# A change to a kernel

A Trainium2 kernel in raw Bass. Each change is traced through the code before it is run; then its result is given, and at the end why.

## The inputs

From the reference program:

~~~python
kernel_name = 'mk_gnn_resnorm_d1_gnn_r8_6c7342'
_drawn_inputs = setup_inputs
def setup_inputs(seed: int=0):
    np.random.seed(seed)
    _w = jnp.asarray
    def _rec_inputs():
        import jax
        import jax.numpy as jnp
        _gk = jax.random.key(seed)
        x = -0.0005121 + 1.001 * jax.random.normal(jax.random.fold_in(_gk, 1), (12500, 64), jnp.float32)
        _s = jax.random.randint(jax.random.fold_in(_gk, 2), (100000,), 0, 12500, jnp.int32)
        _d = jax.random.randint(jax.random.fold_in(_gk, 3), (100000,), 0, 12500, jnp.int32)
        _loop = jnp.arange(12500, dtype=jnp.int32)
        src = jnp.concatenate([_s, _d, _loop])
        dst = jnp.concatenate([_d, _s, _loop])
        _o = jnp.argsort(dst, stable=True)
        src = src[_o]
        dst = dst[_o]
        edge_attr_32 = 0.000216709 + 1.00012 * jax.random.normal(jax.random.fold_in(_gk, 12), (212500, 32), jnp.float32)
        return (x, src, dst, edge_attr_32)
    x, src, dst, edge_attr_32 = _rec_inputs()
    def _L0_gnn_setup():
        import jax, jax.numpy as jnp
        import numpy as np
        N_NODES = 6250
        N_EDGES = 100000
        D_NODE = 64
        D_EDGE = 32
        D_HID = 128
        def _mlp(x, W1, b1, W2, b2):
            return jax.nn.relu(x @ W1 + b1) @ W2 + b2
        key = jax.random.key(seed)
        ks = jax.random.split(key, 12)
        inp = {'nodes': jax.random.normal(ks[0], (N_NODES, D_NODE), dtype=jnp.float32), 'row': jax.random.randint(ks[1], (N_EDGES,), 0, N_NODES, dtype=jnp.int32), 'col': jax.random.randint(ks[2], (N_EDGES,), 0, N_NODES, dtype=jnp.int32), 'edge_features': jax.random.normal(ks[3], (N_EDGES, D_EDGE), dtype=jnp.float32)}
        d_in_msg = 2 * D_NODE + D_EDGE
        inp['mW1'] = jax.random.normal(ks[4], (d_in_msg, D_HID), dtype=jnp.float32) / np.sqrt(d_in_msg)
        inp['mb1'] = jnp.zeros((D_HID,), dtype=jnp.float32)
        inp['mW2'] = jax.random.normal(ks[5], (D_HID, D_NODE), dtype=jnp.float32) / np.sqrt(D_HID)
        inp['mb2'] = jnp.zeros((D_NODE,), dtype=jnp.float32)
        d_in_upd = 2 * D_NODE
        inp['uW1'] = jax.random.normal(ks[6], (d_in_upd, D_HID), dtype=jnp.float32) / np.sqrt(d_in_upd)
        inp['ub1'] = jnp.zeros((D_HID,), dtype=jnp.float32)
        inp['uW2'] = jax.random.normal(ks[7], (D_HID, D_NODE), dtype=jnp.float32) / np.sqrt(D_HID)
        inp['ub2'] = jnp.zeros((D_NODE,), dtype=jnp.float32)
        return inp
    _L0_gnn_all = _L0_gnn_setup()
    _L0_gnn_in = {k: v for k, v in _L0_gnn_all.items() if k in ('mW1', 'mb1', 'mW2', 'mb2', 'uW1', 'ub1', 'uW2', 'ub2')}
    del _L0_gnn_all
    return {'x': x, 'src': src, 'dst': dst, 'edge_attr_32': edge_attr_32, 'L0_gnn_mW1': _L0_gnn_in['mW1'], 'L0_gnn_mb1': _L0_gnn_in['mb1'], 'L0_gnn_mW2': _L0_gnn_in['mW2'], 'L0_gnn_mb2': _L0_gnn_in['mb2'], 'L0_gnn_uW1': _L0_gnn_in['uW1'], 'L0_gnn_ub1': _L0_gnn_in['ub1'], 'L0_gnn_uW2': _L0_gnn_in['uW2'], 'L0_gnn_ub2': _L0_gnn_in['ub2']}
def setup_inputs(seed=0):
    import zlib
    import numpy as np
    out = dict(_drawn_inputs(seed))
    spreads = {'L0_gnn_mb1': (0.0, 0.1),
     'L0_gnn_mb2': (0.0, 0.1),
     'L0_gnn_ub1': (0.0, 0.437),
     'L0_gnn_ub2': (0.0, 0.358)}
    factors = {}
    for name, (base, spread) in spreads.items():
        noise = np.random.default_rng([zlib.crc32(name.encode()), seed]).standard_normal(out[name].shape)
        drawn = base * np.exp(spread * noise) if base else spread * noise
        out[name] = jnp.asarray(drawn.astype(out[name].dtype))
    for name, factor in factors.items():
        out[name] = (out[name] * factor).astype(out[name].dtype)
    return out
~~~

## The kernel

This version passes the check below. Parts that the changes do not touch are left out, as marked.

~~~python
from contextlib import ExitStack
import concourse.bass as bass
from concourse import mybir
F32 = mybir.dt.float32
I32 = mybir.dt.int32
ALU = mybir.AluOpType
ACT = mybir.ActivationFunctionType
AX_X = mybir.AxisListType.X
P = 128
N, E = 12500, 212500
D, DE, H = 64, 32, 128
EPS = 1e-5
TILES = 4
GE = TILES * P
PT = 2 * TILES
PW = PT * P
NG = -(-E // GE)
PAIRS = -(-E // PW)
SLOTS = 4
ITERS = PAIRS // SLOTS
LAST_PAIR = PAIRS - 1
LAST_COUNT = E - LAST_PAIR * PW
TAIL = LAST_COUNT - GE
ET = -(-E // P)
WIN = P - DE
WMAX = N - WIN
NC = 256
NP = NC // 2
CHUNKS = N // NC
LAST = (N - CHUNKS * NC) // 2
LAG = 6
ENDS = CHUNKS + 1 - (ITERS - LAG)
NEAR_END = PAIRS - 3
XC = PT * P
XN = N // XC
XLAST = (N - XN * XC) // 4
XL = 2
TABLE = [(q, P if q < XN else XLAST) for q in range(XN + 1)]
RAW = 5
FIRST = RAW + 1
PREP = 3
DFIRST = 6 * SLOTS
SI, SR = LAST_PAIR // 3, 3
ZEROS_ACT = (1, 3)
ZEROS_DVE = (0, 2, 4, 5, 6)
Q_FITS = 7
Q_WEIGHTS = 8
Q_DST = 4
Q_PAIRS = 9
X_AFTER = {1: 4, 3: 5, 5: 6}
CLEAR = 4096
AHEAD, UPD, Y, CENTER, SQUARES, SCALE, STORE, PUT = -1, 0, 1, 2, 3, 4, 5, 6
STAGES = ((AHEAD, UPD), (Y,), (CENTER, SQUARES), (SCALE, PUT))
GR = H + 1
SUM_ROWS = -(-(N + P) // P) * P
assert SLOTS < RAW < 2 * SLOTS and sorted(ZEROS_ACT + ZEROS_DVE) == list(range(-(-(XN + 1) // XL)))
assert PAIRS == SLOTS * ITERS == SI * SR + 1 and 0 < TAIL < P and LAST <= NP == P and len(STAGES) == SLOTS
assert N == 2 * (CHUNKS * NP + LAST) and N == 4 * (XN * 2 * P + XLAST) and ENDS == 3
def gnn_kernel(nc, x, xT, srcT, dst, dstT, edgeT, mW1, mb1, mW2T, mb2, uW1, ub1, uW2, ub2, out):
    table_src = nc.dram_tensor("table_src", (N, H), F32, kind="Internal").ap()
    table_dst = nc.dram_tensor("table_dst", (N, H), F32, kind="Internal").ap()
    sums_d = nc.dram_tensor("sums_d", (SUM_ROWS, GR), F32, kind="Internal").ap()
    with ExitStack() as ctx:
        def sb(name, shape, dt=F32):
            return ctx.enter_context(nc.sbuf_tensor(name, shape, dt))
        def pb(name, shape):
            return ctx.enter_context(nc.psum_tensor(name, shape, F32))
        def sem(name):
            return ctx.enter_context(nc.semaphore(name))
# ... lines 70 to 75 left out
        idx = sb("idx", [P, SLOTS, PT], I32)
# ... lines 77 to 82 left out
        xwin = sb("xwin", [D + 1, SLOTS, WIN])
# ... lines 84 to 88 left out
        iota = sb("iota", [P, WIN])
        ones = sb("ones", [P, P])
        w_src = sb("w_src", [P, H])
        w_dst = sb("w_dst", [D + 1, H])
        mw2t = sb("mw2t", [D, H])
        mb2c = sb("mb2c", [D, D + 1])
        uw1b = sb("uw1b", [D, H])
        w_agg = sb("w_agg", [H, H])
        w_x = sb("w_x", [D + 1, H])
        ub1c = sb("ub1c", [H, 1])
        uw2 = sb("uw2", [H, D])
        ub2r = sb("ub2r", [1, D])
# ... lines 101 to 134 left out
        g_col_b = lhs[:, 0, GE:GE + P]
        g_spare, g_dcol, g_again, g_to = (deg[:, i:i + 1] for i in range(4))
        mb1b = onehot[:, 0, 0:H]
        g_isrc, g_idst, g_iout = (idx[:, 0, i:i + 1] for i in range(3))
        ps_pre = [pb(f"ps_pre{i}", [P, PW]) for i in range(2)]
        ps_sum = [pb(f"ps_sum{i}", [P, GE]) for i in range(2)]
        ps_win = pb("ps_win", [P, GE])
        ps_node = pb("ps_node", [P, GE])
        ps_turn = [ps_pre[1], ps_node]
        ps_ends = [ps_node[:, :], ps_pre[0][:, 0:GE], ps_pre[0][:, GE:PW]]
        weights_in = sem("weights_in")
        mb1_in = sem("mb1_in")
        node_w_in = sem("node_w_in")
        edge_w_in = sem("edge_w_in")
        w_dst_in = sem("w_dst_in")
# ... lines 150 to 170 left out
        idx_rest_in = sem("idx_rest_in")
        idx_made = sem("idx_made")
# ... lines 173 to 189 left out
        added = sem("added")
# ... lines 191 to 222 left out
        block = ctx.enter_context(nc.Block())
        def after(eng, s, value):
            if not isinstance(value, int) or value > 0:
                eng.wait_ge(s, value)
        def let(eng):
            eng.sem_inc(passed, 1)
        def cols(start, count):
            return slice(start, start + count) if isinstance(start, int) else bass.ds(start, count)
        def pair(it, k, back=0):
            it, k = it + (k - back) // SLOTS, (k - back) % SLOTS
            p = it * SLOTS + k
            return None if isinstance(p, int) and not 0 <= p < PAIRS else (p, it, k)
        def is_last(p):
            return isinstance(p, int) and p == LAST_PAIR
        def hot(k, j, m):
            return onehot[0:m, k, j * WIN:(j + 1) * WIN]
        def parts(p):
            return ((0, TILES, P), (TILES, 1, TAIL)) if is_last(p) else ((0, PT, P),)
        def tiles_of(p):
            return [(first + j, m) for first, t, m in parts(p) for j in range(t)]
        def count_of(p):
            return LAST_COUNT if is_last(p) else PW
        def steps_for_pre(p):
            return 0 if isinstance(p, int) and p < 0 else p + 2 if is_raw(p) else p
        def steps_for_sum(p):
            return 0 if isinstance(p, int) and p < 0 else p + 3
        def steps_for_window(p):
            return p - 2
        def pairs(eng, step, node, tail):
            for it in range(2):
                for k in range(SLOTS):
                    step(it, k)
            with eng.Fori(2, LAG) as it:
                for k in range(SLOTS):
                    step(it, k)
            def both(it, c):
                for k in range(SLOTS):
                    step(it, k)
                    for stage in STAGES[k]:
                        node(c, stage, NP)
            with eng.Fori(LAG, ITERS - 1) as it:
                both(it, it - LAG)
            def end(i, stage):
                c = ITERS - LAG + i
                node(c, stage, NP if c < CHUNKS else LAST, i)
            for i in range(ENDS):
                if i:
                    end(i, AHEAD)
            both(ITERS - 1, ITERS - 1 - LAG)
            end(0, AHEAD)
            end(0, UPD)
            tail(0)
            end(0, Y)
            end(0, CENTER)
            tail(1)
            end(1, UPD)
            end(0, SQUARES)
            tail(2)
            end(1, Y)
            end(0, SCALE)
            end(0, PUT)
            tail(3)
            end(1, CENTER)
            end(1, SQUARES)
            tail(4)
            end(2, UPD)
            end(1, SCALE)
            end(2, Y)
            end(1, PUT)
            end(2, CENTER)
            end(2, SQUARES)
            end(2, SCALE)
            end(2, PUT)
        def is_raw(p):
            return isinstance(p, int) and p < RAW
        def raw(r, j):
            return hid[:, r, j * D:(j + 1) * D] if r < SLOTS else raw_x[:, r - SLOTS, j, :]
        def got(it, k, t):
            first = (RAW + (k - RAW) % SLOTS) // SLOTS
            return (it - first) * (16 * PT) + 16 * t
        def src_by_tile(p, k, j, m):
            ap = idx_all[0:m, p * PT + j:p * PT + j + 1] if isinstance(p, int) else idx[0:m, k, j:j + 1]
            return bass.IndirectOffsetOnAxis(ap=ap, axis=0)
        HALVES = (slice(0, DFIRST * PT), slice(DFIRST * PT, NG * TILES))
        def free(c, slot):
            return c - slot if isinstance(c, int) else c
        def all_nodes(eng, node):
            for k in range(UPD, STORE + 1):
                node(0, k, NP)
            with eng.Fori(1, CHUNKS) as c:
                for k in range(UPD, STORE + 1):
                    node(c, k, NP)
            for k in range(UPD, STORE + 1):
                node(CHUNKS, k, LAST)
        def tiles(eng, tile):
            tile(0, P)
            with eng.Fori(1, ET - 1) as t:
                tile(t, P)
            tile(ET - 1, E - (ET - 1) * P)
        def blocks(eng, part):
            part(0, P)
            with eng.Fori(1, N // P) as b:
                part(b, P)
            part(N // P, N % P)
        def stored(eng, phase):
            for k in range(SLOTS):
                eng.wait_ge(rows_stored[phase][k], 16 * sum(q % SLOTS == k for q, _ in TABLE))
        def load_x(eng, i):
            at = slice(i * XL * XC, min((i + 1) * XL * XC, N))
            eng.dma_start(xdeg[0:D, at], xT[:, at]).then_inc(x_in[i], 16)
        def store_rows(eng, phase, q, m):
            eng.wait_ge(rows_out[phase], q + 1)
            if m == P:
                to = (table_src, table_dst)[phase][q * XC:(q + 1) * XC, :].rearrange("(j p) h -> p j h", j=PT)
                of = rows[phase][:, q % SLOTS, :].rearrange("p (j h) -> p j h", j=PT)
            else:
                to = (table_src, table_dst)[phase][q * XC:q * XC + 4 * m, :].rearrange("(p j) h -> p (j h)", j=4)
                of = rows[phase][0:m, q % SLOTS, 0:4 * H]
            eng.dma_start(to, of).then_inc(rows_stored[phase][q % SLOTS], 16)
        @block.sync
        def _(sp):
            def load_dst(half):
                at = HALVES[half]
                sp.dma_start(dst_i[:, at], dstT[:, at]).then_inc(dst_in[half], 16)
            def load_pair(p, it, k):
                count = count_of(p)
                after(sp, pe_steps, steps_for_pre(p - SLOTS))
                sp.dma_start(lhs[WIN:P, k, 0:count], edgeT[:, cols(p * PW, count)]).then_inc(edge_in[k], 16)
                here = dst[cols(p * PW, count)].rearrange("(a n) -> a n", a=1)
                sp.dma_start(dst_t[0:WIN, k, 0:count], here.broadcast_to([WIN, count])).then_inc(dst_b_in[k], 16)
            def load_window(p, it, k):
                if isinstance(p, int) and SLOTS <= p < SLOTS + PREP:
                    sp.wait_ge(first_wins, 1)
                elif not (isinstance(p, int) and p < SLOTS):
                    sp.wait_ge(pe_steps, steps_for_window(p - SLOTS))
                start = sp.value_load(start_i[0:1, cols(p, 1)], min_val=0, max_val=WMAX)
                sp.dma_start(xwin[0:D, k, :], xT[:, bass.ds(start, WIN)]).then_inc(win_in[k], 16)
            sp.dma_start(idx_all[:, 0:FIRST * PT], srcT[:, 0:FIRST * PT]).then_inc(idx_first_in, 16)
            load_x(sp, 0)
            whole = SI // 16 * 16
            by_three = dst[0:SI * SR * PW].rearrange("(p r n) -> p r n", p=SI, r=SR)
            sp.dma_start(dst_s[0:whole, :, :], by_three[0:whole, :, :]).then_inc(stats_in, 16)
            sp.dma_start(dst_s[whole:SI, :, :], by_three[whole:SI, :, :]).then_inc(stats_in, 16)
            sp.dma_start(dst_x[:, :], dst[E - LAST_COUNT:E].rearrange("(a n) -> a n", a=1)).then_inc(stats_in, 16)
            load_x(sp, 1)
            edge_w = mW1[2 * D:, :].rearrange("p (a h) -> p a h", a=1).broadcast_to([DE, SLOTS, H])
            small = [(rhs[WIN:P, :, :], edge_w, edge_w_in)] + [(to, a, node_w_in) for to, a in (
                (mw2t[:, :], mW2T), (mb2c[:, D:D + 1], mb2), (uw1b[:, :], uW1[D:, :]), (w_x[0:D, :], uW1[0:D, :]),
                (ub1c[:, :], ub1), (uw2[:, :], uW2), (ub2r[:, :], ub2))]
            for q, m in TABLE:
                store_rows(sp, 0, q, m)
                if q == Q_DST:
                    load_dst(0)
                    sp.dma_start(w_dst[0:D, :], mW1[D:2 * D, :]).then_inc(w_dst_in, 16)
                    sp.dma_start(w_dst[D:D + 1, :], mb1).then_inc(w_dst_in, 16)
                if q == Q_PAIRS:
                    sp.wait_ge(starts_ready, 1)
                    for p in range(PREP):
                        load_pair(p, 0, p)
                        load_window(p, 0, p)
                    load_window(PREP, 0, PREP)
                    sp.dma_start(idx_all[:, FIRST * PT:], srcT[:, FIRST * PT:]).then_inc(idx_rest_in, 16)
                if q < len(small):
                    sp.dma_start(small[q][0], small[q][1]).then_inc(small[q][2], 16)
            sp.wait_ge(fits_ready, 1)
            fit = sp.value_load(fits[0:1, 0:1], min_val=0, max_val=1)
            def step(it, k):
                if isinstance(it, int) and (it, k) == (0, 1):
                    load_dst(1)
                if pair(it, k, -SLOTS):
                    load_window(*pair(it, k, -SLOTS))
                if pair(it, k, -PREP):
                    load_pair(*pair(it, k, -PREP))
            def node(c, k, m, i=0):
                if k in (STORE, AHEAD):
                    if i == 0:
                        after(sp, y_made, free(c, i))
                    sp.dma_start(xrow[0:m, i, :, :], x[cols(c * NC, 2 * m), :].rearrange("(p j) f -> p j f", j=2)).then_inc(xrow_in[i], 16)
            with sp.If(fit == 1):
                pairs(sp, step, node, lambda i: None)
                for i in range(ENDS):
                    sp.wait_ge(out_stored[i], 16 if i else 16 * (ITERS - LAG + 1))
            with sp.Else():
                for p in range(PREP):
                    sp.wait_ge(edge_in[p], 16)
                    sp.wait_ge(dst_b_in[p], 16)
                    sp.wait_ge(win_in[p], 16)
                sp.wait_ge(win_in[PREP], 16)
                sp.wait_ge(idx_rest_in, 16)
                sp.wait_ge(onehot_made, 2)
                sp.wait_ge(lhs_made, 2)
                sp.dma_start(mb1b, mb1.broadcast_to([P, H])).then_inc(mb1_in, 16)
                sp.wait_ge(g_zero, 1)
                sp.dma_start(sums_d.rearrange("(r p) g -> p r g", p=P),
                             g_new.rearrange("p (a g) -> p a g", a=1).broadcast_to([P, SUM_ROWS // P, GR])).then_inc(g_cleared, 16)
                def load(t, m):
                    if isinstance(t, int) and t == 0:
# ... lines 420 to 429 left out
                def back(b, m):
                    after(sp, g_turn, b)
                    sp.dma_start(g_old[0:m, :], sums_d[cols(b * P, m), :]).then_inc(g_back, 16)
# ... lines 433 to 436 left out
        def _(pool):
            def then(n, ins):
                ins.then_inc(consts, 1)
                pool.wait_ge(consts, n)
            then(1, nc.gpsimd.memset(ones[:, :], 1.0))
            then(2, nc.gpsimd.memset(ident[:, :], 1.0))
# ... lines 443 to 453 left out
            then(10, nc.gpsimd.memset(bound[:, NEAR_END:PAIRS], float(NC * CHUNKS)))
            pool.wait_ge(idx_first_in, 16)
            for r in range(RAW):
                for j in range(PT):
                    pool.indirect_dma_start(raw(r, j), None, x, src_by_tile(r, r % SLOTS, j, P)).then_inc(raw_got[r], 16)
            pool.wait_ge(fits_ready, 1)
            fit = pool.value_load(fits[0:1, 0:1], min_val=0, max_val=1)
            stored(pool, 0)
            def step(it, k):
                p, it, k = pair(it, k)
                if is_raw(p):
                    return
                if not (isinstance(p, int) and p < 2 * SLOTS):
                    pool.wait_ge(hsum_made, p - SLOTS + 1)
                if not isinstance(p, int):
                    pool.wait_ge(idx_made, p - 2 * SLOTS + 1)
                let(pool)
                for j, m in tiles_of(p):
                    to = gathered_tail if m == TAIL else gathered[k]
                    pool.indirect_dma_start(gath[0:m, k, j * H:(j + 1) * H], None, table_src, src_by_tile(p, k, j, m)).then_inc(to, 16)
            with pool.If(fit == 1):
                pool.wait_ge(idx_rest_in, 16)
                pairs(pool, step, lambda *chunk: None, lambda i: None)
            with pool.Else():
                stored(pool, 1)
                pool.wait_ge(lhs_made, 2)
                for p in range(PREP):
                    pool.wait_ge(edge_in[p], 16)
                    pool.wait_ge(dst_b_in[p], 16)
                nc.gpsimd.memset(g_less, 1.0).then_inc(memsets, 1)
                pool.wait_ge(memsets, 1)
                nc.gpsimd.affine_select(out=g_less, in_=g_less, compare_op=ALU.is_gt, fill=0.0, base=0,
                                        pattern=[[-1, P]], channel_multiplier=1).then_inc(g_consts, 1)
                nc.gpsimd.iota(g_spare, [[0, 1]], base=N, channel_multiplier=1,
                               allow_small_or_imprecise_dtypes=True).then_inc(g_consts, 1)
                pool.wait_ge(g_cleared, 16)
                def tile(t, m):
                    pool.wait_ge(g_isrc_in, t * 16 + 16)
                    pool.wait_ge(g_idst_in, t * 16 + 16)
                    after(pool, g_put, t * 16)
                    let(pool)
                    for got, table, ix, done in ((g_src, table_src, g_isrc, g_src_got), (g_dst, table_dst, g_idst, g_dst_got),
                                                 (g_old, sums_d, g_idst, g_old_got)):
                        pool.indirect_dma_start(got[0:m, :], None, table,
                                                bass.IndirectOffsetOnAxis(ap=ix[0:m, :], axis=0)).then_inc(done, 16)
                    pool.wait_ge(g_done, t + 1)
                    let(pool)
                    pool.indirect_dma_start(sums_d, bass.IndirectOffsetOnAxis(ap=g_iout[0:m, :], axis=0),
                                            g_new[0:m, :], None).then_inc(g_put, 16)
                tiles(pool, tile)
        @block.tensor
        def _(pe):
            pe.wait_ge(weights_in, 16)
            def window(p, it, k):
                pe.wait_ge(win_in[k], it * 16 + 16)
                pe.wait_ge(edge_w_in, 16)
                if not (isinstance(p, int) and p < PREP):
                    pe.wait_ge(rhs_made, p)
                return nc.tensor.matmul(ps_win[0:WIN, k * P:(k + 1) * P], xwin[:, k, :], w_dst[:, :], start=True, stop=True)
            def turn_raw(p):
                pe.wait_ge(raw_got[p], 16 * PT)
                after(pe, hid_made, p - 1)
                for j in range(PT):
                    mm = nc.tensor.transpose(ps_pre[p % 2][0:D, j * P:(j + 1) * P], raw(p, j), ident[:, :])
                mm.then_inc(raw_turned, 1)
            zeroed = {i: (xdeg_zero_act, n + 1) for n, i in enumerate(ZEROS_ACT)}
            zeroed |= {i: (xdeg_zero_dve, n + 2) for n, i in enumerate(ZEROS_DVE)}
            def make_rows(phase, q, m):
                kk, w = ((P, w_src), (D, w_dst))[phase]
                pe.wait_ge(x_in[q // XL], 16)
                pe.wait_ge(*zeroed[q // XL])
                after(pe, rows_out[phase], q - 1)
                for j in range(PT if m == P else 4):
                    of = slice(q * XC + j * P, q * XC + (j + 1) * P) if m == P else slice(q * XC + j, q * XC + 4 * m, 4)
                    mm = nc.tensor.matmul(ps_pre[q % 2][0:m, j * H:(j + 1) * H], xdeg[0:kk, of], w[0:kk, :], start=True, stop=True)
                mm.then_inc(rows_made, 1)
            for q, m in TABLE:
                make_rows(0, q, m)
                if q == Q_FITS:
# ... lines 533 to 538 left out
                    nc.tensor.matmul(ps_sum[0][:, SI * SR:PAIRS], ones[0:1, :], low_x[:, :],
                                     start=True, stop=True).then_inc(bad_summed, 1)
                if q == Q_WEIGHTS:
                    pe.wait_ge(node_w_in, 16 * 7)
                    nc.tensor.matmul(ps_node[:, 0:H], mw2t[:, :], uw1b[:, :], start=True, stop=True)
                    nc.tensor.matmul(ps_node[0:D + 1, H:2 * H], mb2c[:, :], uw1b[:, :], start=True, stop=True).then_inc(node_w, 1)
            pe.wait_ge(fits_ready, 1)
            fit = pe.value_load(fits[0:1, 0:1], min_val=0, max_val=1)
# ... lines 547 to 563 left out
            def summing(p, it, k, part):
                bank = ps_sum[k % 2]
                first, t, m = parts(p)[part]
                pe.wait_ge(hid_made, p + 1 + part)
                pe.wait_ge(onehot_made, p + 1)
                if first == 0:
                    after(pe, added, 2 * (p - 1))
                for j in range(first, first + t):
                    mm = nc.tensor.matmul(bank[:, 0:WIN], hid[0:m, k, j * H:(j + 1) * H], hot(k, j, m),
                                          start=(j == 0), stop=(m == TAIL or j == PT - 1))
                if part == len(parts(p)) - 1:
                    mm = nc.tensor.matmul(bank[:, P:P + WIN], deg[0:WIN, k:k + 1].broadcast_to([WIN, P]), ident[0:WIN, 0:WIN],
                                          start=True, stop=True)
                return mm
            def step(it, k):
                before = pair(it, k, 1)
                if before and is_raw(before[0]):
                    turn_raw(before[0])
                if pair(it, k, 2):
                    done = summing(*pair(it, k, 2), 0)
                if before and is_raw(before[0]):
                    pre(*before)
                if pair(it, k, -1) and not is_raw(pair(it, k, -1)[0]):
                    done = pre(*pair(it, k, -1))
                if pair(it, k, -PREP):
                    done = window(*pair(it, k, -PREP))
                done.then_inc(pe_steps, 1)
            def tail(i):
                if i == 0:
                    summing(*pair(ITERS, 0, 2), 0).then_inc(pe_steps, 1)
                if i == 3:
                    summing(*pair(ITERS, 0, 1), 0)
                    summing(*pair(ITERS, 0, 1), 1).then_inc(pe_steps, 1)
            def node(c, k, m, i=0, general=False):
                bank = ps_ends[i]
                if k == UPD:
                    if general:
                        pe.wait_ge(g_copied, 2 * (N // P + 1))
                    else:
                        done = {CHUNKS - 1: NEAR_END, CHUNKS: PAIRS}[c] if isinstance(c, int) and c >= CHUNKS - 1 else (c + (LAG - 1)) * SLOTS
                        pe.wait_ge(added, 2 * done)
                        if i:
                            pe.wait_ge(hsum_made, PAIRS - 1)
                    after(pe, y_made, free(c, i))
                    if isinstance(c, int) or not general:
                        pe.wait_ge(node_w_out, 2)
                    at = cols(c * NC, 2 * m)
                    nc.tensor.matmul(bank[:, 0:2 * m], w_agg[:, :], agg[:, at], start=True, stop=False)
                    nc.tensor.matmul(bank[:, 0:2 * m], w_x[:, :], xdeg[0:D + 1, at], start=False, stop=True).then_inc(upd_pre, 1)
                if k == Y:
                    pe.wait_ge(upd_made, c + 1)
                    for j in range(2):
                        to = bank[0:m, 2 * P + j * D:2 * P + (j + 1) * D]
                        nc.tensor.matmul(to, upd[:, i, j:2 * m:2], uw2[:, :], start=True, stop=False)
                        mm = nc.tensor.matmul(to, ones[0:1, 0:m], ub2r[:, 0:D], start=False, stop=True)
                    mm.then_inc(y_pre, 1)
            with pe.If(fit == 1):
# ... lines 621 to 623 left out
                mm.then_inc(first_wins, 1)
                pe.wait_ge(rows_out[0], len(TABLE))
                pairs(pe, step, node, tail)
            with pe.Else():
                pe.wait_ge(rows_out[0], len(TABLE))
                pe.wait_ge(w_dst_in, 32)
                for q, m in TABLE:
                    make_rows(1, q, m)
                def tile(t, m):
                    pe.wait_ge(g_e_in, t * 16 + 16)
                    pe.wait_ge(g_col, t + 1)
                    nc.tensor.matmul(ps_pre[0][0:m, 0:H], g_e[:, 0:m], g_w, start=True, stop=True)
                    nc.tensor.transpose(ps_turn[0][0:m, 0:m], g_col_b[0:m, 0:m], ident[0:m, 0:m]).then_inc(g_mm, 1)
                    pe.wait_ge(g_ready, t + 1)
                    nc.tensor.matmul(ps_sum[0][0:m, 0:GR], g_same[0:m, 0:m], g_h[0:m, :], start=True, stop=True).then_inc(g_comb, 1)
                tiles(pe, tile)
                def part(b, m):
                    pe.wait_ge(g_back, b * 16 + 16)
                    after(pe, g_copied, 2 * b)
                    nc.tensor.transpose(ps_turn[0][:, 0:m], g_old[0:m, 0:H], ident[0:m, 0:m])
                    nc.tensor.transpose(ps_turn[1][0:D + 1, 0:m], g_old[0:m, GR - D - 1:GR], ident[0:m, 0:m]).then_inc(g_turn, 1)
                blocks(pe, part)
                all_nodes(pe, lambda c, k, m: node(c, k, m, 0, True))
        @block.scalar
        def _(act):
            act.dma_start(w_src[0:D, :], mW1[0:D, :]).then_inc(weights_in, 16)
            act.wait_ge(consts, 1)
            def zeros(i):
                to = xdeg[D:P, i * XL * XC:min((i + 1) * XL * XC, N)]
                nc.scalar.activation(to, ones[D:P, 0:1].broadcast_to([P - D, to.shape[1]]), ACT.Copy, scale=0.0).then_inc(xdeg_zero_act, 1)
            for i, x in zip(ZEROS_ACT, (2, 3)):
                load_x(act, x)
                zeros(i)
            def copy_raw(p):
                act.wait_ge(raw_turned, p + 1)
                after(act, raw_pre, p)
                nc.scalar.copy(raw_t[0:D, :], ps_pre[p % 2][0:D, :]).then_inc(raw_copied, 1)
            def copy_window(p, it, k):
                act.wait_ge(first_wins, 1) if isinstance(p, int) and p < PREP else act.wait_ge(pe_steps, steps_for_window(p))
                nc.scalar.copy(rhs[0:WIN, k, :], ps_win[0:WIN, k * P:(k + 1) * P]).then_inc(rhs_made, 1)
            def copy_rows(q, m):
                act.wait_ge(rows_made, q + 1)
                after(act, rows_stored[0][q % SLOTS], q // SLOTS * 16)
                width = XC if m == P else 4 * H
                nc.scalar.copy(rows[0][0:m, q % SLOTS, 0:width], ps_pre[q % 2][0:m, 0:width]).then_inc(rows_out[0], 1)
            for q, m in TABLE:
                copy_rows(q, m)
                if q in X_AFTER:
                    load_x(act, X_AFTER[q])
                if q == Q_WEIGHTS:
                    act.wait_ge(node_w, 1)
                    nc.scalar.copy(w_agg[:, :], ps_node[:, 0:H]).then_inc(node_w_out, 1)
                    nc.scalar.copy(w_x[D:D + 1, :], ps_node[D:D + 1, H:2 * H]).then_inc(node_w_out, 1)
            act.wait_ge(fits_ready, 1)
            fit = act.value_load(fits[0:1, 0:1], min_val=0, max_val=1)
            def relu_raw(p):
                after(act, pe_steps, steps_for_sum(p - SLOTS))
                act.wait_ge(raw_pre, p + 1)
                nc.scalar.activation(hid[:, p % SLOTS, :], ps_pre[p % 2][:, :], ACT.Relu).then_inc(hid_made, 1)
                act.wait_ge(hid_made, p + 1)
                act.sem_inc(hsum_made, 1)
            def relu(p, it, k, part):
                first, t, m = parts(p)[part]
                act.wait_ge(hsum_made, p + 1 + part)
                h = hid[0:m, k, first * H:(first + t) * H]
                nc.scalar.activation(h, h, ACT.Relu).then_inc(hid_made, 1)
            def step(it, k):
                before = pair(it, k, 1)
                if before and is_raw(before[0]):
                    copy_raw(before[0])
                    relu_raw(before[0])
                elif before:
                    relu(*before, 0)
                if pair(it, k, 1 - PREP) and not (isinstance(it, int) and pair(it, k, 1 - PREP)[0] < PREP):
                    copy_window(*pair(it, k, 1 - PREP))
            def tail(i):
                if i in (1, 3):
                    relu(*pair(ITERS, 0, 1), i // 2)
            def node(c, k, m, i=0):
                if k == UPD:
                    act.wait_ge(upd_pre, c + 1)
                    after(act, y_pre, free(c, i))
                    nc.scalar.activation(upd[:, i, 0:2 * m], ps_ends[i][:, 0:2 * m], ACT.Relu, bias=ub1c[:, 0:1]).then_inc(upd_made, 1)
                if k == SQUARES:
                    act.wait_ge(yc_made, c + 1)
                    after(act, yout_made, free(c, i))
                    for j in range(2):
                        nc.scalar.activation(sq[0:m, i, j, :], yc[0:m, i, j, :], ACT.Square,
                                             accum_out=stat[0:m, i, 2, j:j + 1]).then_inc(var_made, 1)
                    act.wait_ge(var_made, 2 * c + 2)
                    nc.scalar.activation(stat[0:m, i, 3, :], stat[0:m, i, 2, :], ACT.Sqrt, bias=eps[0:m, 0:1],
                                         scale=1.0 / D).then_inc(dev_made, 1)
                if k in (STORE, PUT):
                    act.wait_ge(yout_made, c + 1)
                    act.dma_start(out[cols(c * NC, 2 * m), :].rearrange("(p j) f -> p j f", j=2),
                                  yout[0:m, i, :, :]).then_inc(out_stored[i], 16)
# ... lines 720 to 726 left out
                def part(b, m):
                    act.wait_ge(g_turn, b + 1)
                    at = cols(b * P, m)
                    nc.scalar.copy(agg[:, at], ps_turn[0][:, 0:m]).then_inc(g_copied, 1)
                    nc.scalar.copy(xdeg[D:D + 1, at], ps_turn[1][D:D + 1, 0:m]).then_inc(g_copied, 1)
# ... lines 732 to 735 left out
        def _(dve):
            steps = [0]
            def link(ins):
                steps[0] += 1
                ins.then_inc(chain, 1)
                dve.wait_ge(chain, steps[0])
            def zeros(i):
                nc.vector.memset(xdeg[D:P, i * XL * XC:min((i + 1) * XL * XC, N)], 0.0).then_inc(xdeg_zero_dve, 1)
# ... lines 744 to 771 left out
            link(nc.vector.tensor_tensor(latest[:, :], latest[:, :], ps_sum[0][0:1, PAIRS:PAIRS + 1], ALU.add))
            nc.vector.tensor_scalar(fits[:, :], latest[:, :], 0.0, None, ALU.is_equal).then_inc(fits_ready, 1)
            nc.vector.tensor_copy(start_i[:, :], ps_sum[0][0:1, 0:PAIRS])
            link(nc.vector.tensor_copy(start_b[:, :], ps_sum[0][:, 0:PAIRS]))
            def relative(half):
                at = HALVES[half]
                groups_of = slice(at.start // PT, at.stop // PT)
                dve.wait_ge(dst_in[half], 16)
                nc.vector.tensor_copy(dst_rel[:, at], dst_i[:, at]).then_inc(dst_made, 1)
                dve.wait_ge(dst_made, 2 * half + 1)
                by_group = dst_rel[:, at].rearrange("p (s t) -> p s t", t=PT)
                count = groups_of.stop - groups_of.start
                starts = start_b[:, groups_of].rearrange("p (s a) -> p s a", a=1)
                nc.vector.tensor_tensor(by_group, by_group, starts.broadcast_to([P, count, PT]), ALU.subtract).then_inc(dst_made, 1)
                dve.wait_ge(dst_made, 2 * half + 2)
            relative(0)
            link(nc.vector.tensor_scalar(place[:, :], start_b[:, :], lane[:, 0:1], None, ALU.add))
            dve.sem_inc(starts_ready, 1)
            def onehots(p, it, k):
                after(dve, pe_steps, steps_for_sum(p - SLOTS))
                for first, t, m in parts(p):
                    to = onehot[0:m, k, first * WIN:(first + t) * WIN].rearrange("p (t w) -> p t w", t=t)
                    at = dst_rel[0:m, cols(p * PT + first, t)].rearrange("p (t a) -> p t a", a=1)
                    nums = iota[0:m, :].rearrange("p (a w) -> p a w", a=1)
                    ins = nc.vector.tensor_tensor(to, nums.broadcast_to([m, t, WIN]), at.broadcast_to([m, t, WIN]), ALU.is_equal)
                ins.then_inc(onehot_made, 1)
            def turned(p, it, k):
                count = count_of(p)
                dve.wait_ge(dst_b_in[k], it * 16 + 16)
                after(dve, pe_steps, steps_for_sum(p - SLOTS))
                whole = lhs[0:WIN, k, 0:count]
                nc.vector.tensor_scalar(whole, whole.bitcast(I32), place[0:WIN, cols(p, 1)], 0.0, ALU.is_equal,
                                        ALU.add, accum_out=deg[0:WIN, k:k + 1]).then_inc(lhs_made, 1)
            for p in range(2):
                turned(p, 0, p)
# ... lines 807 to 810 left out
            def add_gathered(p, it, k, part):
                first, t, m = parts(p)[part]
                if isinstance(p, int) and p == RAW:
                    dve.wait_ge(hsum_made, RAW)
                dve.wait_ge(pe_steps, steps_for_pre(p))
                dve.wait_ge(gathered_tail, 16) if part else dve.wait_ge(gathered[k], got(it, k, t))
                at = slice(first * H, (first + t) * H)
                nc.vector.tensor_tensor(hid[0:m, k, at], ps_pre[k % 2][0:m, at], gath[0:m, k, at], ALU.add).then_inc(hsum_made, 1)
            ends = {}
            def copy_idx(p, it, k):
                if isinstance(p, int) and p == 2 * SLOTS:
                    dve.wait_ge(idx_rest_in, 16)
                nc.vector.tensor_copy(idx[:, k, :], idx_all[:, cols(p * PT, PT)]).then_inc(idx_made, 1)
            def add_sums(p, it, k):
                dve.wait_ge(pe_steps, steps_for_sum(p))
                after(dve, added, 2 * p)
                if isinstance(p, int) and p in ends:
                    start = ends[p]
                else:
                    start = dve.value_load(start_i[0:1, cols(p, 1)], min_val=0, max_val=WMAX)
                at = bass.ds(start, WIN)
                nc.vector.tensor_tensor(agg[:, at], agg[:, at], ps_sum[k % 2][:, 0:WIN], ALU.add).then_inc(added, 1)
                nc.vector.tensor_tensor(xdeg[D:D + 1, at], xdeg[D:D + 1, at], ps_sum[k % 2][D:D + 1, P:P + WIN],
                                        ALU.add).then_inc(added, 1)
            def step(it, k):
                if isinstance(it, int) and (it, k) == (1, 0):
                    relative(1)
                if isinstance(it, int) and (it, k) == (ITERS - 1, 0):
                    ends[LAST_PAIR] = dve.value_load(start_i[0:1, LAST_PAIR:PAIRS], min_val=0, max_val=WMAX)
                before = pair(it, k, 1)
                if before and not is_raw(before[0]):
                    add_gathered(*before, 0)
                ahead = pair(it, k, 1 - SLOTS)
                if ahead and not (isinstance(it, int) and (ahead[0] < 2 * SLOTS or it == ITERS - 1)):
                    copy_idx(*ahead)
                if not (isinstance(it, int) and pair(it, k)[0] < 2):
                    onehots(*pair(it, k))
                after_this = pair(it, k, -1)
                if after_this and not (isinstance(it, int) and after_this[0] < 2):
                    turned(*after_this)
                if pair(it, k, 3):
                    add_sums(*pair(it, k, 3))
            def tail(i):
                if i == 0:
                    add_sums(*pair(ITERS, 0, 3))
                if i == 1:
                    add_gathered(*pair(ITERS, 0, 1), 0)
                if i == 2:
                    add_sums(*pair(ITERS, 0, 2))
                if i == 3:
                    add_gathered(*pair(ITERS, 0, 1), 1)
                if i == 4:
                    add_sums(*pair(ITERS, 0, 1))
            def node(c, k, m, i=0):
                whole = [m, 2, D]
                if k == CENTER:
                    dve.wait_ge(y_pre, c + 1)
                    dve.wait_ge(xrow_in[i], 16 if i else c * 16 + 16)
                    after(dve, yout_made, free(c, i))
                    nc.vector.tensor_tensor(y[0:m, i, :, :], ps_ends[i][0:m, 2 * P:2 * P + 2 * D].rearrange("p (j f) -> p j f", j=2),
                                            xrow[0:m, i, :, :], ALU.add).then_inc(y_made, 1)
                    dve.wait_ge(y_made, c + 1)
                    nc.vector.tensor_reduce(stat[0:m, i, 1, :], y[0:m, i, :, :], AX_X, ALU.add).then_inc(y_sum, 1)
                    dve.wait_ge(y_sum, c + 1)
                    total = stat[0:m, i, 1, :].rearrange("p (j a) -> p j a", a=1)
                    nc.vector.scalar_tensor_tensor(out=yc[0:m, i, :, :], in0=total.broadcast_to(whole), scalar=-1.0 / D,
                                                   in1=y[0:m, i, :, :], op0=ALU.mult, op1=ALU.add).then_inc(yc_made, 1)
                if k == SCALE:
                    dve.wait_ge(dev_made, c + 1)
                    after(dve, out_stored[i], 0 if i else c * 16)
                    nc.vector.reciprocal(stat[0:m, i, 0, :], stat[0:m, i, 3, :]).then_inc(inv_made, 1)
                    dve.wait_ge(inv_made, c + 1)
                    inv = stat[0:m, i, 0, :].rearrange("p (j a) -> p j a", a=1)
                    nc.vector.tensor_tensor(yout[0:m, i, :, :], yc[0:m, i, :, :], inv.broadcast_to(whole), ALU.mult).then_inc(yout_made, 1)
            dve.wait_ge(cleared, 2)
            dve.wait_ge(node_w_in, 16 * 7)
            with dve.If(fit == 1):
                pairs(dve, step, node, tail)
# ... lines 889 to 906 left out
                    def then(ins, n):
                        ins.then_inc(g_step, 1)
                        dve.wait_ge(g_step, t * 10 + n)
# ... lines 910 to 929 left out
def kernel(**inputs):
# ... lines 931 to 935 left out
    def by_tile(a):
        return _np.pad(a, (0, NG * GE - E)).reshape(NG * TILES, P).T
# ... lines 938 to 946 left out
    for name, a in zip(names, laid):
        a = _np.ascontiguousarray(a)
        arrays[f"in_{name}_dram"] = a
        args.append(nc.dram_tensor(f"in_{name}_dram", a.shape, _mybir.dt.from_np(a.dtype), kind="ExternalInput").ap())
    args.append(nc.dram_tensor("out_0_dram", (N, D), F32, kind="ExternalOutput").ap())
# ... lines 952 to 955 left out
~~~

## The check

Each version is built for the chip and then run in the instruction-level simulator with its race detector on. The run must end, and the outputs must be finite and agree with the reference within bounds. A version can fail by a data race, a semaphore race, a deadlock, NaN or inf, wrong values, a read of memory that it has not written, or a refusal by the build. The simulator fills memory that was never written with NaN and refuses most reads of bytes that still belong to an earlier tile.

## Change 1, to the kernel above

~~~diff
--- before.py
+++ after.py
@@ -36,7 +36,7 @@
 XLAST = (N - XN * XC) // 4
 XL = 2
 TABLE = [(q, P if q < XN else XLAST) for q in range(XN + 1)]
-RAW = 5
+RAW = 6
 FIRST = RAW + 1
 PREP = 3
 DFIRST = 6 * SLOTS
@@ -46,8 +46,8 @@
 Q_FITS = 7
 Q_WEIGHTS = 8
 Q_DST = 4
-Q_PAIRS = 9
-X_AFTER = {1: 4, 3: 5, 5: 6}
+Q_PAIRS = 8
+X_AFTER = {0: 3, 1: 4, 3: 5, 5: 6}
 CLEAR = 4096
 AHEAD, UPD, Y, CENTER, SQUARES, SCALE, STORE, PUT = -1, 0, 1, 2, 3, 4, 5, 6
 STAGES = ((AHEAD, UPD), (Y,), (CENTER, SQUARES), (SCALE, PUT))
@@ -138,8 +138,8 @@
         g_isrc, g_idst, g_iout = (idx[:, 0, i:i + 1] for i in range(3))
         ps_pre = [pb(f"ps_pre{i}", [P, PW]) for i in range(2)]
         ps_sum = [pb(f"ps_sum{i}", [P, GE]) for i in range(2)]
-        ps_win = pb("ps_win", [P, GE])
         ps_node = pb("ps_node", [P, GE])
+        ps_iota = pb("ps_iota", [P, GE])
         ps_turn = [ps_pre[1], ps_node]
         ps_ends = [ps_node[:, :], ps_pre[0][:, 0:GE], ps_pre[0][:, GE:PW]]
         weights_in = sem("weights_in")
@@ -236,6 +236,9 @@
             return isinstance(p, int) and p == LAST_PAIR
         def hot(k, j, m):
             return onehot[0:m, k, j * WIN:(j + 1) * WIN]
+        def win(p, k):
+            at = 2 * P + (p // 2 * P if isinstance(p, int) and p < PREP else 0)
+            return ps_sum[(k + 1) % 2][0:WIN, at:at + P]
         def parts(p):
             return ((0, TILES, P), (TILES, 1, TAIL)) if is_last(p) else ((0, PT, P),)
         def tiles_of(p):
@@ -248,11 +251,11 @@
             return 0 if isinstance(p, int) and p < 0 else p + 3
         def steps_for_window(p):
             return p - 2
-        def pairs(eng, step, node, tail):
-            for it in range(2):
+        def pairs(eng, step, node, tail, peeled=2):
+            for it in range(peeled):
                 for k in range(SLOTS):
                     step(it, k)
-            with eng.Fori(2, LAG) as it:
+            with eng.Fori(peeled, LAG) as it:
                 for k in range(SLOTS):
                     step(it, k)
             def both(it, c):
@@ -272,22 +275,23 @@
             end(0, AHEAD)
             end(0, UPD)
             tail(0)
+            tail(1)
             end(0, Y)
+            end(1, UPD)
+            tail(2)
+            tail(3)
             end(0, CENTER)
-            tail(1)
-            end(1, UPD)
             end(0, SQUARES)
-            tail(2)
+            tail(4)
             end(1, Y)
+            tail(5)
+            end(2, UPD)
             end(0, SCALE)
             end(0, PUT)
-            tail(3)
             end(1, CENTER)
             end(1, SQUARES)
-            tail(4)
-            end(2, UPD)
+            end(2, Y)
             end(1, SCALE)
-            end(2, Y)
             end(1, PUT)
             end(2, CENTER)
             end(2, SQUARES)
@@ -359,16 +363,12 @@
                 sp.dma_start(xwin[0:D, k, :], xT[:, bass.ds(start, WIN)]).then_inc(win_in[k], 16)
             sp.dma_start(idx_all[:, 0:FIRST * PT], srcT[:, 0:FIRST * PT]).then_inc(idx_first_in, 16)
             load_x(sp, 0)
+            load_x(sp, 1)
             whole = SI // 16 * 16
             by_three = dst[0:SI * SR * PW].rearrange("(p r n) -> p r n", p=SI, r=SR)
             sp.dma_start(dst_s[0:whole, :, :], by_three[0:whole, :, :]).then_inc(stats_in, 16)
             sp.dma_start(dst_s[whole:SI, :, :], by_three[whole:SI, :, :]).then_inc(stats_in, 16)
             sp.dma_start(dst_x[:, :], dst[E - LAST_COUNT:E].rearrange("(a n) -> a n", a=1)).then_inc(stats_in, 16)
-            load_x(sp, 1)
-            edge_w = mW1[2 * D:, :].rearrange("p (a h) -> p a h", a=1).broadcast_to([DE, SLOTS, H])
-            small = [(rhs[WIN:P, :, :], edge_w, edge_w_in)] + [(to, a, node_w_in) for to, a in (
-                (mw2t[:, :], mW2T), (mb2c[:, D:D + 1], mb2), (uw1b[:, :], uW1[D:, :]), (w_x[0:D, :], uW1[0:D, :]),
-                (ub1c[:, :], ub1), (uw2[:, :], uW2), (ub2r[:, :], ub2))]
             for q, m in TABLE:
                 store_rows(sp, 0, q, m)
                 if q == Q_DST:
@@ -382,8 +382,6 @@
                         load_window(p, 0, p)
                     load_window(PREP, 0, PREP)
                     sp.dma_start(idx_all[:, FIRST * PT:], srcT[:, FIRST * PT:]).then_inc(idx_rest_in, 16)
-                if q < len(small):
-                    sp.dma_start(small[q][0], small[q][1]).then_inc(small[q][2], 16)
             sp.wait_ge(fits_ready, 1)
             fit = sp.value_load(fits[0:1, 0:1], min_val=0, max_val=1)
             def step(it, k):
@@ -463,17 +461,17 @@
                 p, it, k = pair(it, k)
                 if is_raw(p):
                     return
-                if not (isinstance(p, int) and p < 2 * SLOTS):
+                if not (isinstance(p, int) and p < RAW + SLOTS):
                     pool.wait_ge(hsum_made, p - SLOTS + 1)
                 if not isinstance(p, int):
-                    pool.wait_ge(idx_made, p - 2 * SLOTS + 1)
+                    pool.wait_ge(idx_made, p - 3 * SLOTS + 2)
                 let(pool)
                 for j, m in tiles_of(p):
                     to = gathered_tail if m == TAIL else gathered[k]
                     pool.indirect_dma_start(gath[0:m, k, j * H:(j + 1) * H], None, table_src, src_by_tile(p, k, j, m)).then_inc(to, 16)
             with pool.If(fit == 1):
                 pool.wait_ge(idx_rest_in, 16)
-                pairs(pool, step, lambda *chunk: None, lambda i: None)
+                pairs(pool, step, lambda *chunk: None, lambda i: None, peeled=3)
             with pool.Else():
                 stored(pool, 1)
                 pool.wait_ge(lhs_made, 2)
@@ -508,8 +506,8 @@
                 pe.wait_ge(win_in[k], it * 16 + 16)
                 pe.wait_ge(edge_w_in, 16)
                 if not (isinstance(p, int) and p < PREP):
-                    pe.wait_ge(rhs_made, p)
-                return nc.tensor.matmul(ps_win[0:WIN, k * P:(k + 1) * P], xwin[:, k, :], w_dst[:, :], start=True, stop=True)
+                    pe.wait_ge(rhs_made, p - 1)
+                return nc.tensor.matmul(win(p, k), xwin[:, k, :], w_dst[:, :], start=True, stop=True)
             def turn_raw(p):
                 pe.wait_ge(raw_got[p], 16 * PT)
                 after(pe, hid_made, p - 1)
@@ -568,6 +566,7 @@
                 pe.wait_ge(onehot_made, p + 1)
                 if first == 0:
                     after(pe, added, 2 * (p - 1))
+                    pe.wait_ge(rhs_made, min(p + SLOTS, PAIRS) if isinstance(p, int) else p + SLOTS)
                 for j in range(first, first + t):
                     mm = nc.tensor.matmul(bank[:, 0:WIN], hid[0:m, k, j * H:(j + 1) * H], hot(k, j, m),
                                           start=(j == 0), stop=(m == TAIL or j == PT - 1))
@@ -591,8 +590,9 @@
             def tail(i):
                 if i == 0:
                     summing(*pair(ITERS, 0, 2), 0).then_inc(pe_steps, 1)
-                if i == 3:
+                if i == 2:
                     summing(*pair(ITERS, 0, 1), 0)
+                if i == 4:
                     summing(*pair(ITERS, 0, 1), 1).then_inc(pe_steps, 1)
             def node(c, k, m, i=0, general=False):
                 bank = ps_ends[i]
@@ -651,8 +651,14 @@
             def zeros(i):
                 to = xdeg[D:P, i * XL * XC:min((i + 1) * XL * XC, N)]
                 nc.scalar.activation(to, ones[D:P, 0:1].broadcast_to([P - D, to.shape[1]]), ACT.Copy, scale=0.0).then_inc(xdeg_zero_act, 1)
-            for i, x in zip(ZEROS_ACT, (2, 3)):
-                load_x(act, x)
+            edge_w = mW1[2 * D:, :].rearrange("p (a h) -> p a h", a=1).broadcast_to([DE, SLOTS, H])
+            small = [(rhs[WIN:P, :, :], edge_w, edge_w_in)] + [(to, a, node_w_in) for to, a in (
+                (mw2t[:, :], mW2T), (mb2c[:, D:D + 1], mb2), (uw1b[:, :], uW1[D:, :]), (w_x[0:D, :], uW1[0:D, :]),
+                (ub1c[:, :], ub1), (uw2[:, :], uW2), (ub2r[:, :], ub2))]
+            load_x(act, 2)
+            for to, of, done in small:
+                act.dma_start(to, of).then_inc(done, 16)
+            for i in ZEROS_ACT:
                 zeros(i)
             def copy_raw(p):
                 act.wait_ge(raw_turned, p + 1)
@@ -660,7 +666,8 @@
                 nc.scalar.copy(raw_t[0:D, :], ps_pre[p % 2][0:D, :]).then_inc(raw_copied, 1)
             def copy_window(p, it, k):
                 act.wait_ge(first_wins, 1) if isinstance(p, int) and p < PREP else act.wait_ge(pe_steps, steps_for_window(p))
-                nc.scalar.copy(rhs[0:WIN, k, :], ps_win[0:WIN, k * P:(k + 1) * P]).then_inc(rhs_made, 1)
+                after(act, added, 2 * (p - SLOTS))
+                nc.scalar.copy(rhs[0:WIN, k, :], win(p, k)).then_inc(rhs_made, 1)
             def copy_rows(q, m):
                 act.wait_ge(rows_made, q + 1)
                 after(act, rows_stored[0][q % SLOTS], q // SLOTS * 16)
@@ -786,13 +793,14 @@
                 dve.wait_ge(dst_made, 2 * half + 2)
             relative(0)
             link(nc.vector.tensor_scalar(place[:, :], start_b[:, :], lane[:, 0:1], None, ALU.add))
+            link(nc.vector.tensor_copy(ps_iota[:, 0:WIN], iota[:, :]))
             dve.sem_inc(starts_ready, 1)
             def onehots(p, it, k):
                 after(dve, pe_steps, steps_for_sum(p - SLOTS))
                 for first, t, m in parts(p):
                     to = onehot[0:m, k, first * WIN:(first + t) * WIN].rearrange("p (t w) -> p t w", t=t)
                     at = dst_rel[0:m, cols(p * PT + first, t)].rearrange("p (t a) -> p t a", a=1)
-                    nums = iota[0:m, :].rearrange("p (a w) -> p a w", a=1)
+                    nums = ps_iota[0:m, 0:WIN].rearrange("p (a w) -> p a w", a=1)
                     ins = nc.vector.tensor_tensor(to, nums.broadcast_to([m, t, WIN]), at.broadcast_to([m, t, WIN]), ALU.is_equal)
                 ins.then_inc(onehot_made, 1)
             def turned(p, it, k):
@@ -818,8 +826,6 @@
                 nc.vector.tensor_tensor(hid[0:m, k, at], ps_pre[k % 2][0:m, at], gath[0:m, k, at], ALU.add).then_inc(hsum_made, 1)
             ends = {}
             def copy_idx(p, it, k):
-                if isinstance(p, int) and p == 2 * SLOTS:
-                    dve.wait_ge(idx_rest_in, 16)
                 nc.vector.tensor_copy(idx[:, k, :], idx_all[:, cols(p * PT, PT)]).then_inc(idx_made, 1)
             def add_sums(p, it, k):
                 dve.wait_ge(pe_steps, steps_for_sum(p))
@@ -835,13 +841,14 @@
             def step(it, k):
                 if isinstance(it, int) and (it, k) == (1, 0):
                     relative(1)
+                    dve.wait_ge(idx_rest_in, 16)
                 if isinstance(it, int) and (it, k) == (ITERS - 1, 0):
                     ends[LAST_PAIR] = dve.value_load(start_i[0:1, LAST_PAIR:PAIRS], min_val=0, max_val=WMAX)
                 before = pair(it, k, 1)
                 if before and not is_raw(before[0]):
                     add_gathered(*before, 0)
                 ahead = pair(it, k, 1 - SLOTS)
-                if ahead and not (isinstance(it, int) and (ahead[0] < 2 * SLOTS or it == ITERS - 1)):
+                if ahead and not (isinstance(it, int) and (ahead[0] < 3 * SLOTS or it == ITERS - 1)):
                     copy_idx(*ahead)
                 if not (isinstance(it, int) and pair(it, k)[0] < 2):
                     onehots(*pair(it, k))
@@ -859,7 +866,7 @@
                     add_sums(*pair(ITERS, 0, 2))
                 if i == 3:
                     add_gathered(*pair(ITERS, 0, 1), 1)
-                if i == 4:
+                if i == 5:
                     add_sums(*pair(ITERS, 0, 1))
             def node(c, k, m, i=0):
                 whole = [m, 2, D]
~~~

### Trace

1. Inventory, in diff order.
- Constants: `RAW` 5→6 (so `FIRST`=7), `Q_PAIRS` 9→8, `X_AFTER` gains `0: 3`.
- PSUM: `ps_win` goes and `ps_iota` comes. `win(p, k)` places windows in `ps_sum[(k+1)%2]` from column 256.
- `pairs` gains `peeled`, and the ending sequence is reordered, with tails 0..5.
- sync: `load_x(sp, 1)` moves earlier and the `small` loads leave. gpsimd: the slot wait, the `idx_made` value and `peeled=3` change.
- tensor: `rhs_made` waits change, and tails 2 and 4 split the last sum. scalar: issues `small`, and `copy_window` waits on `added`.
- vector: writes `ps_iota`, reads it in `onehots`, moves the `idx_rest_in` wait, starts `copy_idx` later, and moves tail 5.

2. Numbers. PW=1024, PAIRS=208, ITERS=52, LAST_COUNT=532, TAIL=20, CHUNKS=48, 13 table entries, 7 x blocks. The assertion 4<RAW<8 holds. PSUM: `ps_pre` 4 banks, `ps_sum` 2, `ps_node` 1, `ps_iota` 1, which makes 8. `raw_x`'s declaration is left out. If it is sized by RAW-SLOTS it grows 2 KiB per partition, and the space total cannot be formed.

3. x loads: sync issues 0 and 1, scalar 2, then 3, 4, 5, 6 after q=0, 1, 3, 5. Each block is loaded once. `zeros(1)` and `zeros(3)` write rows D:P, disjoint from the loads' rows 0:D.

4. `small`: one `edge_w_in` and seven `node_w_in` increments, matching `16 * 7`. The old `rows_out` wait ahead of these DMAs is lost. Could a memset hit the same bytes? Only `mb2c[:, D:D + 1]` of `mb2c` is loaded, and `w_x[D:D + 1]` comes from scalar later. Who fills `mb2c`'s other columns is left out; no printed line conflicts.

5. `Q_PAIRS`=8: could sync's wait on `starts_ready` block the table copies? Scalar's copy at q=12 needs `rows_stored[0][0]` at 48, from q=0, 4, 8. `store_rows(8)` precedes the wait. The vector chain needs tensor's work at q=7 and `load_dst(0)` at q=4, both ahead. No cycle.

6. Six raw pairs. The first 56 index columns cover raw columns 0..47. At tensor step 5, `pre(4)` and `pre(6)` share `ps_pre[0]`; at step 6, `pre(5)` and `pre(7)` share `ps_pre[1]`. The old version had the same pairing at steps 4 and 5. `pre`'s waits are left out, but `relu_raw(p)` raises `hsum_made` after finishing. `turn_raw(5)` overwrites `ps_pre[1]` after `hid_made` 4, when pair 3 is read. `add_gathered(6)` waits for `hsum_made` 6 and six steps; `summing(2)` ran in step 4, so hid slot 2 is free.

7. Gathers. Pairs 6, 7, 8, 9 are first users of gath slots 2, 3, 0, 1. Pair 10 waits for `hsum_made` 7, meaning pair 6 is consumed. `got` gives first trips 1, 1, 2, 2 for k=2, 3, 0, 1, so each first wait is 128. A layout of `raw_x` over `gath` would matter here, but that line is unseen.

8. `copy_idx`: integer trips 0 and 1 reach at most ahead=10, all skipped. Loop trip it=2, k=0 copies pair 11, giving `idx_made`=1; pair p gives p-10. Pool's first register trip is pair 12: 12-12+2=2. Middle, pair 100: 90. Last, pair 203: 193. Integer trips use `idx_all`. The idx slot overwritten at vector step p belonged to gather p-1, which `add_gathered(p-1)` just awaited. `idx_rest_in` is awaited at (1,0), before pair 11.

9. Window placement. Windows 0, 1, 2 go to bank 1 at 256, bank 0 at 256, bank 1 at 384; window 3 goes to bank 0 at 256. Each is 128 columns wide and ends within 512; sums use 0:96 and degrees 128:224. The Trainium skill's PSUM page says a starting matmul clears written bits over the whole bank and touched quadrants. Does a window fall inside an open sum? Each `summing` issues its eight matmuls together before `window`. Only the last pair is split, and no window remains then.

10. Bank collisions, tensor against readers. Step p writes sum p-2 and window p+3, both in bank p%2. `summing(p-2)` first waits `added` 2(p-3), so sum p-4 is read out, and `rhs_made` p+2, so window p+1 is copied. For p=100: 194 and 102. At steps 0 and 1 no sum exists: window 3 waits `rhs_made` 2, so window 1 has left bank 0; window 4 waits for 3, so windows 0 and 2 have left bank 1. The earlier statistics in `ps_sum[0]` were read before `starts_ready`, which precedes every `win_in`.

11. Scalar against vector: the PSUM page counts read against read as a collision too. After step p, vector reads sum p-2 and scalar reads window p+3 from the same bank. `after(act, added, 2 * (p - SLOTS))`, for window p+3, demands 2(p-1), through sum p-2. Window 5 demands 2, which is sum 0. The next sum in that bank, p, waits `rhs_made` p+4, through window p+3. Collision closed in both directions.

12. Does that ring deadlock? Tensor step p needs scalar's copy of window p+1 at scalar step p-1, which needs sum p-4 at vector step p-1, which needs tensor through step p-2. Start: step 2 needs `rhs_made` 4; scalar step 1 supplies window 3 after `pre(0)` in tensor step 1. Progress holds. `min(p + SLOTS, PAIRS)` caps sums 205..207 at 208; `copy_window(207)` runs at scalar step 205.

13. `ps_iota`: vector writes fp32 through `link`, so the chain wait orders the read. `onehots` has one PSUM tensor input, with `dst_rel` in SBUF, which is legal. No other printed access touches that bank.

14. Ending, chunks 46, 47, 48. Tensor: UPD46 (added 408), sum 206 (`pe_steps` 209), Y46, UPD47 (added 410, `hsum_made` 207), sum 207 part 0 (added 412, `hid_made` 208), part 1 (`hid_made` 209, `pe_steps` 210), Y47, UPD48 (added 416), Y48.

15. Vector: sum 205, gathered 207 part 0, sum 206 (needs 209), tail gather, CENTER46, sum 207 (needs 210), SCALE46. Scalar: UPD46, relu, UPD47, relu tail, SQUARES46, UPD48, PUT46. Each wait has an earlier supplier: UPD48 on scalar needs sum 207, which vector does before SCALE46; SQUARES46 needs CENTER46. CENTER47 needs Y47, and SCALE47 needs SQUARES47, which follows PUT46.

16. Do ending banks clash? Chunk 47 takes `ps_pre[0]`'s first bank after gathered 206; chunk 48 takes its second. Pair 207 reads `ps_pre[1]`. Sum 206 reads `ps_sum[0]` while sum 207 writes `ps_sum[1]`, after sum 205 was added. UPD47 reads nodes 12032..12287; `bound` 12288 from pair 205 guards the additions that may still run.

17. Weighing: no printed line yields a fault. The riskiest new access is scalar's window copy from a sum bank, closed by its `added` wait together with `rhs_made` in `summing`. What is left is hidden allocation of `raw_x` and the initialisation of `mb2c`. The forecast is a pass.

Verdict before the run: it passes the check (chance of passing: 80 in 100).

### Result

The version passed the check. It also gave the right result on a Trainium2 chip.

## Why change 1 passed

A near version failed with a data race:

~~~text
RaceCondition: Single-core race (core 0)
READ(idx) without proper synchronization with prior op WRITE(idx) which is DVE instruction #71, but this READ is only synchronized with DVE instructions through #70.
Prior Instruction I-3491 : DVE TensorCopy out=[dt.int32@idx_set:[[32, 128], [1, 8]]] in=[dt.int32@idx_all_set:R[DVE_tmp_3500][[1664, 128], [1, 8]]]  update:S[idx_made]++1
[cut]
~~~

From that version to this one:

~~~diff
--- before.py
+++ after.py
@@ -465,5 +465,5 @@
                     pool.wait_ge(hsum_made, p - SLOTS + 1)
                 if not isinstance(p, int):
-                    pool.wait_ge(idx_made, p - 3 * SLOTS + 1)
+                    pool.wait_ge(idx_made, p - 3 * SLOTS + 2)
                 let(pool)
                 for j, m in tiles_of(p):
@@ -827,6 +827,4 @@
             ends = {}
             def copy_idx(p, it, k):
-                if isinstance(p, int) and p == 3 * SLOTS:
-                    dve.wait_ge(idx_rest_in, 16)
                 nc.vector.tensor_copy(idx[:, k, :], idx_all[:, cols(p * PT, PT)]).then_inc(idx_made, 1)
             def add_sums(p, it, k):
@@ -844,4 +842,5 @@
                 if isinstance(it, int) and (it, k) == (1, 0):
                     relative(1)
+                    dve.wait_ge(idx_rest_in, 16)
                 if isinstance(it, int) and (it, k) == (ITERS - 1, 0):
                     ends[LAST_PAIR] = dve.value_load(start_i[0:1, LAST_PAIR:PAIRS], min_val=0, max_val=WMAX)
~~~

The near version broke at the count between `copy_idx` on vector and the register-indexed gathers on gpsimd. The guard `(ahead[0] < 3 * SLOTS or it == ITERS - 1)` skips copies only where `it` is a Python integer. The integer trips 0 and 1 reach at most pair 10, which is skipped. The loop from it=2 starts at k=0 with ahead=11, so `idx_made`=1 belongs to pair 11, and pair p's copy raises it to p-10.

Pool, with `peeled=3`, first uses a register at pair 12 and must see 2. `pool.wait_ge(idx_made, p - 3 * SLOTS + 2)` asks for 2 there, and p-10 throughout.

The near version asked for p-11, one copy short. Its message says so: the READ of `idx` is synchronized "through #70" while the write is #71, a `TensorCopy` that updates `idx_made`.

The near version's `p == 3 * SLOTS` test sat in `copy_idx`, which by this guard never receives integer pair 12, so its `idx_rest_in` wait is never emitted. Here the wait stands at `(1, 0)`, before the first copy. The message reports nothing about that wait, and no fault is shown there: vector's first copy comes after `add_gathered(6)`, whose gathers gpsimd issues after its own `pool.wait_ge(idx_rest_in, 16)`.

The deciding rule, from the code and the message: the awaited value must include the copy that wrote the slot.

The trace in hindsight. Step 8 decided it: first copy pair 11, `idx_made` p-10, pair 12 waiting for 2, pair 100 for 90, pair 203 for 193; all recount correctly, as does the `idx_rest_in` order. Steps 9 to 12 close the shared `ps_sum` banks with both new waits.

Step 2's assertion 4<RAW<8 is a range check, and 6 satisfies it.

Steps 2, 4, 6 and 7 rested on left-out lines: `raw_x`'s declaration and possible overlay, `mb2c`'s filling, and `pre`'s waits. The pass settles these for the simulator, and the correct result on the chip is separate evidence. Step 17's choice of riskiest access differs from the fault the near version showed, which lay in step 8's count.

To carry over. When a change moves where a producer's copies begin or how many loop trips are peeled, recount the semaphore value from the first copy actually emitted, and check that an integer-only guard inside the producer is ever reached.
